# GpSimd setup of the mask and of the padding rows of the key and query stacks in a fused cross-attention and MoE kernel

A Trainium2 kernel in raw Bass, reviewed for correctness before it was run.

## The reference

~~~python
import numpy as np
import jax
import jax.numpy as jnp
def _softmax(x, axis=-1):
    return jax.nn.softmax(x, axis=axis)
def _gelu(x):
    return jax.nn.gelu(x, approximate=True)
def _silu(x):
    return jax.nn.silu(x)
def _sigmoid(x):
    return jax.nn.sigmoid(x)
def _layernorm(x, axis=-1, eps=1e-05):
    m = jnp.mean(x, axis=axis, keepdims=True)
    v = jnp.var(x, axis=axis, keepdims=True)
    return (x - m) / jnp.sqrt(v + eps)
def _scatter_add(tgt, idx, src, axis=0):
    return tgt.at[idx].add(src)
def _segment_sum(src, seg, n):
    return jax.ops.segment_sum(src, seg, n)
kernel_name = 'mk_xattn_ffn_d1_seqx_r8_21a750'
def setup_inputs(seed: int=0):
    np.random.seed(seed)
    _w = jnp.asarray
    def _rec_inputs():
        import jax
        import jax.numpy as jnp
        _rk = jax.random.key(seed)
        x = 7.22e-05 + 1 * jax.random.normal(jax.random.fold_in(_rk, 1), (16, 128, 256), jnp.float32)
        _lenS = 128 - jax.random.randint(jax.random.fold_in(_rk, 7), (16,), 0, max(1, 128 // 4) + 1, jnp.int32)
        _lenS2 = 128 - jax.random.randint(jax.random.fold_in(_rk, 8), (16,), 0, max(1, 128 // 4) + 1, jnp.int32)
        _ctx_2048P = jax.random.normal(jax.random.fold_in(_rk, 11), (16, 16, 256), jnp.float32)
        _ctx_2048c = jax.random.dirichlet(jax.random.fold_in(_rk, 511), 0.3 * jnp.ones((16,), jnp.float32), (16, 128))
        _ctx_2048t = jnp.einsum('bsk,bkd->bsd', _ctx_2048c, _ctx_2048P)
        _ctx_2048t = _ctx_2048t * jax.lax.rsqrt(jnp.mean(jnp.square(_ctx_2048t)) + 1e-12) * 0.953939
        ctx_2048 = 4.13588e-05 + 0.999923 * (_ctx_2048t + 0.3 * jax.random.normal(jax.random.fold_in(_rk, 611), (16, 128, 256), jnp.float32))
        return (x, ctx_2048)
    x, ctx_2048 = _rec_inputs()
    def _L0_xattn_setup():
        import jax, jax.numpy as jnp
        import numpy as np
        import math
        EMBED = 256
        HEADS = 32
        GROUPS = 8
        GROUP_HEADS = HEADS // GROUPS
        HEAD_DIM = EMBED // HEADS
        B, S = (4, 128)
        key = jax.random.key(seed)
        ks = jax.random.split(key, 8)
        sc = 0.02
        return {'q': jax.random.normal(ks[0], (B, S, EMBED), jnp.float32), 'k': jax.random.normal(ks[1], (B, S, EMBED), jnp.float32), 'v': jax.random.normal(ks[2], (B, S, EMBED), jnp.float32), 'Wq': jax.random.normal(ks[3], (EMBED, EMBED), jnp.float32) * sc, 'Wk': jax.random.normal(ks[4], (GROUPS * HEAD_DIM, EMBED), jnp.float32) * sc, 'Wv': jax.random.normal(ks[5], (GROUPS * HEAD_DIM, EMBED), jnp.float32) * sc, 'Wfc': jax.random.normal(ks[6], (EMBED, EMBED), jnp.float32) * sc, 'bfc': jnp.zeros((EMBED,), jnp.float32)}
    _L0_xattn_all = _L0_xattn_setup()
    _L0_xattn_in = {k: v for k, v in _L0_xattn_all.items() if k in ('Wq', 'Wk', 'Wv', 'Wfc', 'bfc')}
    del _L0_xattn_all
    def _L0_ffn_setup():
        import jax, jax.numpy as jnp
        import numpy as np
        TOP_K = 4
        key = jax.random.key(seed)
        ks = jax.random.split(key, 8)
        B, S, D, E, H, HS = (2, 256, 256, 16, 128, 512)
        scaled = lambda k, shape, fan: jax.random.normal(k, shape, jnp.float32) * fan ** (-0.5)
        return {'x': jax.random.normal(ks[0], (B, S, D), jnp.float32), 'w_router': scaled(ks[1], (D, E), D), 'we1': scaled(ks[2], (E, D, H), D), 'we3': scaled(ks[3], (E, D, H), D), 'we2': scaled(ks[4], (E, H, D), H), 'ws1': scaled(ks[5], (D, HS), D), 'ws3': scaled(ks[6], (D, HS), D), 'ws2': scaled(ks[7], (HS, D), HS)}
    _L0_ffn_all = _L0_ffn_setup()
    _L0_ffn_in = {k: v for k, v in _L0_ffn_all.items() if k in ('w_router', 'we1', 'we3', 'we2', 'ws1', 'ws3', 'ws2')}
    del _L0_ffn_all
    return {'x': x, 'ctx_2048': ctx_2048, 'L0_xattn_Wq': _L0_xattn_in['Wq'], 'L0_xattn_Wk': _L0_xattn_in['Wk'], 'L0_xattn_Wv': _L0_xattn_in['Wv'], 'L0_xattn_Wfc': _L0_xattn_in['Wfc'], 'L0_xattn_bfc': _L0_xattn_in['bfc'], 'L0_ffn_w_router': _L0_ffn_in['w_router'], 'L0_ffn_we1': _L0_ffn_in['we1'], 'L0_ffn_we3': _L0_ffn_in['we3'], 'L0_ffn_we2': _L0_ffn_in['we2'], 'L0_ffn_ws1': _L0_ffn_in['ws1'], 'L0_ffn_ws3': _L0_ffn_in['ws3'], 'L0_ffn_ws2': _L0_ffn_in['ws2']}
def reference(x, ctx_2048, L0_xattn_Wq, L0_xattn_Wk, L0_xattn_Wv, L0_xattn_Wfc, L0_xattn_bfc, L0_ffn_w_router, L0_ffn_we1, L0_ffn_we3, L0_ffn_we2, L0_ffn_ws1, L0_ffn_ws3, L0_ffn_ws2):
    import jax
    import jax.numpy as jnp
    def _L0_xattn_ref(q, k, v, Wq, Wk, Wv, Wfc, bfc):
        import jax, jax.numpy as jnp
        import numpy as np
        import math
        EMBED = 256
        HEADS = 32
        GROUPS = 8
        GROUP_HEADS = HEADS // GROUPS
        HEAD_DIM = EMBED // HEADS
        B, S = (4, 128)
        N, S_, _ = q.shape
        qh = (q @ Wq.T).reshape(N, S_, HEADS, HEAD_DIM).transpose(0, 2, 1, 3)
        kh = (k @ Wk.T).reshape(N, S_, GROUPS, HEAD_DIM).transpose(0, 2, 1, 3)
        vh = (v @ Wv.T).reshape(N, S_, GROUPS, HEAD_DIM).transpose(0, 2, 1, 3)
        kh = jnp.repeat(kh, GROUP_HEADS, axis=1)
        vh = jnp.repeat(vh, GROUP_HEADS, axis=1)
        score = jnp.einsum('bhqd,bhkd->bhqk', qh, kh) / math.sqrt(HEAD_DIM)
        attn = jax.nn.softmax(score, axis=-1)
        out = jnp.einsum('bhqk,bhkd->bhqd', attn, vh)
        out = out.transpose(0, 2, 1, 3).reshape(N, S_, EMBED)
        return out @ Wfc.T + bfc
    def _L0_ffn_ref(x, w_router, we1, we3, we2, ws1, ws3, ws2):
        import jax, jax.numpy as jnp
        import numpy as np
        TOP_K = 4
        B, S, D = x.shape
        T = B * S
        E = w_router.shape[1]
        xt = x.reshape(T, D)
        probs = jax.nn.softmax(xt @ w_router, axis=-1)
        top_w, top_i = jax.lax.top_k(probs, TOP_K)
        top_w = top_w / jnp.sum(top_w, axis=-1, keepdims=True)
        cw = jnp.zeros((T, E), xt.dtype).at[jnp.arange(T)[:, None], top_i].add(top_w)
        g = jax.nn.silu(jnp.einsum('td,edh->teh', xt, we1)) * jnp.einsum('td,edh->teh', xt, we3)
        g = g * cw[:, :, None]
        moe_out = jnp.einsum('teh,ehd->td', g, we2)
        shared = jax.nn.silu(xt @ ws1) * (xt @ ws3) @ ws2
        k = TOP_K
        out = shared / (k + 1) + moe_out * (k / (k + 1))
        return out.reshape(B, S, D)
    x = x + _L0_xattn_ref(_layernorm(x, axis=-1), ctx_2048, ctx_2048, L0_xattn_Wq, L0_xattn_Wk, L0_xattn_Wv, L0_xattn_Wfc, L0_xattn_bfc)
    x = x + _L0_ffn_ref(_layernorm(x, axis=-1), L0_ffn_w_router, L0_ffn_we1, L0_ffn_we3, L0_ffn_we2, L0_ffn_ws1, L0_ffn_ws3, L0_ffn_ws2)
    return x
_drawn_inputs = setup_inputs
def setup_inputs(seed=0):
    import zlib
    import numpy as np
    out = dict(_drawn_inputs(seed))
    spreads = {'L0_xattn_bfc': (0.0, 0.1)}
    factors = {'L0_xattn_Wq': 8.0, 'L0_xattn_Wk': 8.0}
    for name, (base, spread) in spreads.items():
        noise = np.random.default_rng([zlib.crc32(name.encode()), seed]).standard_normal(out[name].shape)
        drawn = base * np.exp(spread * noise) if base else spread * noise
        out[name] = jnp.asarray(drawn.astype(out[name].dtype))
    for name, factor in factors.items():
        out[name] = (out[name] * factor).astype(out[name].dtype)
    return out
~~~

## The kernel before

This version failed with a data race:

~~~text
RaceCondition: Serialization hazard (Pool instruction with Q7 core 6 writing SBUF partitions 96-111 then Pool instruction with Q7 core 0 writing SBUF partitions 96-111): the earlier instruction is Pool instruction #10 and engine Pool is only synchronized with Pool instructions through #9 when the current instruction issues; two Q7 cores both reading, or both writing, the same 16 SBUF partitions at the same time can corrupt data and hang the Pool engine (seen on trn2 hardware). Make the Pool engine wait for the earlier instruction's completion before it issues the current one.
Earlier instruction:
I-830 :  PL TensorScalarAffineSelect wait:S[part_ones]>=2 out=[dt.float32@in_part_set:[[12, 128], [1, 12]]] in=[R[Pool_zero], dt.float32@in_part_set:[[12, 128], [1, 12]]] base=7 pattern=[[32, 3], [8, 4]] channel_multiplier=-1 compare_op=AluOpType.is_ge fill_value=nan  update:S[part_made]++1
Current instruction:
I-833 :  PL Memset out=[dt.float32@ks0_set+98304:[[1024, 32], [1, 1024]]] mode=Const constant=0  update:S[ks_zero]++1
~~~

Parts that the change does not touch are left out, as marked.

~~~python
import concourse.bass as bass
from concourse import mybir
from contextlib import ExitStack
P = 128
D = 256
KC = D // P
NB = 16
S = 128
T = NB * S
HD = 8
GROUPS, GH = 8, 4
HEADS = GROUPS * GH
QUADS = 4
HALVES = GROUPS // QUADS
PARTS = 3
GROUP_ROWS = QUADS * HD
ROWS = PARTS * GROUP_ROWS
SCALE = 1.0 / HD ** 0.5
EPS = 1e-5
CH = 512
NC = T // CH
CT = CH // P
E = 16
TOP = 4
SHARED = 4
UNITS = SHARED + E
WU = 3 * D
EARLY = 6
QCOLS = HALVES * GH * S
STACKS = 4
PAIRS = GROUPS // 2
PR = PAIRS
QR = 2
VW = 32
GR = 3
LATE = 3
def build(nc, x, ctxT, WqT, WkT, WvT, WfcT, bfc, wr, W, out):
    f32, f32r, f16, bf16 = mybir.dt.float32, mybir.dt.float32r, mybir.dt.float16, mybir.dt.bfloat16
    ALU, ACT, AX = mybir.AluOpType, mybir.ActivationFunctionType, mybir.AxisListType.X
    q_dram = nc.dram_tensor("q_scratch", [ROWS, HALVES * GH, T], f32, kind="Internal").ap()
# ... lines 41 to 45 left out
    with ExitStack() as ctx:
        def sb(name, shape, dt, where=ctx):
            return where.enter_context(nc.sbuf_tensor(name, shape, dt))
        def sem(name):
            return ctx.enter_context(nc.semaphore(name))
# ... lines 51 to 65 left out
        with att:
# ... lines 67 to 90 left out
            O = sb("O", [P, D], f32, att)
            OT = sb("OT", [P, KC, P], f32, att)
# ... lines 93 to 116 left out
        def banks(shapes):
            with ExitStack() as here:
                return [here.enter_context(nc.psum_tensor(name, shape, f32)) for name, shape in shapes]
# ... lines 120 to 136 left out
        ks_zero, ks_ready, ks_made = sem("ks_zero"), sem("ks_ready"), sem("ks_made")
        part_ones, part_made = sem("part_ones"), sem("part_made")
        dve_steps = sem("dve_steps")
        warm_made, var_made, root_made = sem("warm_made"), sem("var_made"), sem("root_made")
# ... lines 141 to 158 left out
        ghi_made, glo_made, down_done = sem("ghi_made"), sem("glo_made"), sem("down_done")
        y_made, yT_psum, final, stored = sem("y_made"), sem("yT_psum"), sem("final"), sem("stored")
        class Steps:
            def __init__(self, eng, s):
                self.eng, self.s, self.n = eng, s, 0
            def link(self, ins):
                ins.then_inc(self.s, 1)
                self.n = self.n + 1
                self.eng.wait_ge(self.s, self.n)
        def known(v):
            return isinstance(v, int)
        def wait(eng, s, v):
            if not known(v) or v > 0:
                eng.wait_ge(s, v)
        def batches(eng, body):
            body(0, 0, 0)
            with eng.Fori(0, (NB - STACKS) // STACKS) as i:
                for u in range(1, STACKS + 1):
                    body(STACKS * i + u, u % STACKS, i + u // STACKS)
            for b in range(NB - STACKS + 1, NB):
                body(b, b % STACKS, b // STACKS)
        CUTS = ((0, 1), (2, 3), (4, 5), ())
        Q_PART, K_PART = (0, 1, 0), (0, 0, 1)
        def first(b):
            return known(b) and b == 0
        def last(b):
            return known(b) and b == NB - 1
        def slot_after(slot, turn, by):
            return (slot + by) % STACKS, turn + (slot + by) // STACKS
        def exists(b):
            return not known(b) or 0 <= b < NB
        STACKED = 16 * PARTS * HALVES
        def g_slot_used(n, u):
            return n - (GR - 1) if u >= GR else n - (UNITS % GR) + 1 if u < UNITS % GR else n - (UNITS % GR) - GR + 1
        block = ctx.enter_context(nc.Block())
        @block.sync
        def _(sp):
            sp.dma_start(cT[:, :, 0:CH], ctx_t[:, :, 0:CH]).then_inc(ctx_in[0], 16)
            for c in range(NC):
                sp.dma_start(xres[:, c * CT:(c + 1) * CT, :], x_t[:, c * CT:(c + 1) * CT, :]).then_inc(x_in[c], 16)
            def load_stack(b, slot):
                sp.dma_start(qs[slot][0:ROWS, :].bitcast(f32).rearrange("p (g t) -> p g t", t=S),
                             q_dram.rearrange("p g (b t) -> p g b t", t=S)[:, :, bass.ds(b, 1), :]
                             .rearrange("p g b t -> p g (b t)")).then_inc(stack_in[slot], 16)
            def store(c, part):
                for half in range(HALVES):
                    sp.dma_start(q_dram[part * GROUP_ROWS:(part + 1) * GROUP_ROWS, half * GH:(half + 1) * GH,
                                        c * CH:(c + 1) * CH].rearrange("r j t -> j r t"),
                                 qhl[c % QR][:, half, Q_PART[part], :].bitcast(f32)).then_inc(stacked[c], 16)
            def load_row(b, slot):
                sp.wait_ge(row_made, b + 1)
                sp.dma_start(qs[slot][ROWS:ROWS + QUADS, :].bitcast(f32), mrow[slot][:].bitcast(f32))\
                  .then_inc(row_in[slot], 16)
            for c in range(NC):
                if c == NC - 1:
                    sp.wait_ge(fill_made, STACKS)
                    load_row(0, 0)
                sp.wait_ge(q_hi_made, HALVES * (c + 1))
                for part in (0, 2):
                    store(c, part)
                sp.wait_ge(q_lo_made, HALVES * (c + 1))
                store(c, 1)
                if c == 0:
                    sp.wait_ge(stacked[0], STACKED)
                    for b in range(STACKS):
                        load_stack(b, b)
            def sp_batch(b, slot, turn):
                if not first(b):
                    load_row(b, slot)
                if first(b):
                    for c in range(1, NC):
                        sp.wait_ge(stacked[c], STACKED)
                elif exists(b + STACKS - 1):
                    sp.wait_ge(st_psum, PAIRS * b)
                    load_stack(b + STACKS - 1, (slot + STACKS - 1) % STACKS)
            batches(sp, sp_batch)
            for c in range(NC):
                sp.wait_ge(final, 2 * (c + 1))
                sp.dma_start(out_t[:, c * CT:(c + 1) * CT, :], xres[:, c * CT:(c + 1) * CT, :]).then_inc(stored, 16)
            sp.wait_ge(stored, 16 * NC)
        @block.scalar
        def _(act):
            act.dma_start(wk[:], weight_view(WkT)).then_inc(wk_in, 16)
            act.dma_start(wv[:], weight_view(WvT)).then_inc(wv_in, 16)
            act.dma_start(wq[:], weight_view(WqT)).then_inc(wq_in, 16)
            for c in range(1, NC):
                act.dma_start(cT[:, :, c * CH:(c + 1) * CH], ctx_t[:, :, c * CH:(c + 1) * CH]).then_inc(ctx_in[c], 16)
            act.dma_start(bias[:], bfc.partition_broadcast(P)).then_inc(bias_in, 16)
            act.dma_start(wfc[:], weight_view(WfcT)).then_inc(wfc_in, 16)
            act.dma_start(wr_raw[:], weight_view(wr)).then_inc(wr_in, 16)
            def roots(c, bs):
                act.wait_ge(var_made, c + 1)
                act.activation(root[:, bs], var[:, bs], ACT.Sqrt).then_inc(root_made, 1)
            act.wait_ge(warm_made, 1)
            act.activation(warm[:], warm[:], ACT.Sqrt)
            def high_k(c, half):
                act.wait_ge(k_psum, HALVES * c + half + 1)
                act.activation(kst[0:ROWS, half, c * CH:(c + 1) * CH], psK[:], ACT.Copy).then_inc(k_hi_made, 1)
            for c in range(NC):
                if c == 0:
                    roots(0, slice(0, CT))
                high_k(c, 0)
                act.wait_ge(xT_psum, c + 1)
                wait(act, q_psum, 2 * c)
                act.activation(xT[:], psT[:], ACT.Copy).then_inc(xT_made, 1)
                high_k(c, 1)
                if c + 1 < NC:
                    roots(c + 1, slice((c + 1) * CT, (c + 2) * CT))
                for half in range(HALVES):
                    act.wait_ge(q_psum, 2 * c + half + 1)
                    if half == 0 and c >= QR:
                        act.wait_ge(stacked[c - QR], STACKED)
                    act.activation(qhl[c % QR][:, half, 0, :], psQ[half][:], ACT.Copy).then_inc(q_hi_made, 1)
            def act_oT(b):
                act.wait_ge(oT_psum, b + 1)
                act.activation(OT[:].rearrange("p k t -> p (k t)"), psM[:, 0:D], ACT.Copy).then_inc(oT_made, 1)
            def act_batch(b, slot, turn):
                for p in range(PAIRS):
                    n, r = PAIRS * b + p, p
                    if p == 3 and not first(b):
                        act_oT(b - 1)
                    act.wait_ge(st_psum, n + 1)
                    wait(act, pv_done, n - PR + 1)
                    act.activation(phi[r][:], psST[p % 2][:], ACT.Exp, scale=SCALE).then_inc(phi_made, 1)
                    wait(act, plo_made, n - PR + 1)
                    act.activation(p32[r][:], psST[p % 2][:], ACT.Exp, scale=SCALE).then_inc(p32_made, 1)
            batches(act, act_batch)
            act_oT(NB - 1)
            roots(NC, slice(0, NB))
            def high_x2(c):
                act.wait_ge(x2_psum, c + 1)
                for k in range(KC):
                    act.activation(x2hi[:, k, c * CH:(c + 1) * CH], x2_banks[c % 2][k][:], ACT.Copy)\
                       .then_inc(x2_hi_made, 1)
            def silu(n, u):
                act.wait_ge(up_done, n + 1)
                wait(act, glo_made, n - 1)
                act.activation(h[u % 2][:], psH[u % 2][:], ACT.Silu).then_inc(silu_done, 1)
            def high_g(n, u):
                act.wait_ge(prod_done, n + 1)
                wait(act, down_done, g_slot_used(n, u))
                act.activation(ghi[u % GR][:], h[u % 2][:], ACT.Copy).then_inc(ghi_made, 1)
            high_x2(0)
            high_x2(1)
            silu(0, 0)
            high_x2(2)
            high_g(0, 0)
            high_x2(3)
            silu(1, 1)
            high_g(1, 1)
            for c in range(NC):
                act.wait_ge(logitsT_psum, c + 1)
                act.activation(logitsT[c], psC[c % 2][0:2 * E, :], ACT.Copy)\
                   .then_inc(logitsT_made, 1)
            act.wait_ge(shifted, 1)
            act.activation(pr[:], lg[:], ACT.Exp).then_inc(exps, 1)
            for u in range(2, SHARED):
                silu(u, u)
                high_g(u, u)
            for c in range(NC):
                act.wait_ge(cwT_psum, c + 1)
                act.activation(cwT[:, c * CH:(c + 1) * CH], psC[c % 2][0:2 * E, :], ACT.Copy).then_inc(cwT_made, 1)
            def act_y(c):
                act.wait_ge(down_done, UNITS * (c + 1))
                for m in range(KC):
                    act.activation(ysb[m], psY[m][:], ACT.Copy).then_inc(y_made, 1)
            def act_chunk(c):
                for u in range(SHARED if first(c) else 0, UNITS):
                    silu(UNITS * c + u, u)
                    high_g(UNITS * c + u, u)
                    if u == 1:
                        act_y(c - 1)
            act_chunk(0)
            with act.Fori(1, NC) as c:
                act_chunk(c)
            act_y(NC - 1)
        @block.gpsimd
        def _(pool):
            pool.memset(ident[:], 0.0).then_inc(ident_zero, 1)
            pool.wait_ge(ident_zero, 1)
            pool.affine_select(out=ident[:], in_=ident[:], compare_op=ALU.not_equal, fill=1.0, base=0,
                               pattern=[[-1, P]], channel_multiplier=1).then_inc(ident_made, 1)
            def load_raw(u):
                wait(pool, w_lo, u - 1)
                pool.dma_start(raw[u % 2][:], W[u]).then_inc(raw_in[u % 2], 16)
            def cut_lo(u):
                pool.wait_ge(w_hi, u + 1)
                pool.tensor_tensor(Wu[u][:, 1, :], raw[u % 2][:], Wu[u][:, 0, :].bitcast(f32), ALU.subtract)\
                    .then_inc(w_lo, 1)
                if u + 2 < UNITS:
                    load_raw(u + 2)
            pool.memset(in_part[:], 1.0).then_inc(part_ones, 1)
            pool.wait_ge(part_ones, 1)
            pool.affine_select(out=in_part[:], in_=in_part[:], compare_op=ALU.is_ge, fill=0.0, base=0,
                               pattern=[[-GROUP_ROWS, PARTS], [-HD, QUADS]], channel_multiplier=1).then_inc(part_ones, 1)
            pool.wait_ge(part_ones, 2)
            pool.affine_select(out=in_part[:], in_=in_part[:], compare_op=ALU.is_ge, fill=0.0, base=HD - 1,
                               pattern=[[GROUP_ROWS, PARTS], [HD, QUADS]], channel_multiplier=-1).then_inc(part_made, 1)
            load_raw(0)
            load_raw(1)
            for slot in range(STACKS):
                rows = ks[slot][ROWS:P, :, :, :].rearrange("p q h t -> p q (h t)")
                pool.memset(ks[slot][ROWS:P, :, :, :].bitcast(f32), 0.0).then_inc(ks_zero, 1)
                pool.memset(qs[slot][ROWS:P, :].bitcast(f32), 0.0).then_inc(fill_made, 1)
                pool.wait_ge(ks_zero, slot + 1)
                pool.wait_ge(fill_made, slot + 1)
                pool.affine_select(out=rows, in_=rows.bitcast(f32), compare_op=ALU.not_equal, fill=-1.0, base=0,
                                   pattern=[[-1, QUADS], [0, HALVES * S]], channel_multiplier=1).then_inc(ks_ready, 1)
                pool.wait_ge(ks_ready, slot + 1)
            pool.wait_ge(bias_in, 16)
            for c in range(NC):
                pool.wait_ge(xn_made, CT * (c + 1))
                here = xres[:, c * CT:(c + 1) * CT, :]
                pool.tensor_tensor(here, here, bias[:].unsqueeze(1).broadcast_to([P, CT, D]), ALU.add)\
                    .then_inc(bias_added, 1)
                for u in CUTS[c]:
                    cut_lo(u)
            def pool_batch(b, slot, turn):
                for p in range(PAIRS):
                    n, r = PAIRS * b + p, p
                    pool.wait_ge(p32_made, n + 1)
                    wait(pool, pv_done, n - PR + 1)
                    pool.tensor_tensor(plo[r][:], p32[r][:], phi[r][:], ALU.subtract).then_inc(plo_made, 1)
            batches(pool, pool_batch)
            pool.wait_ge(x1_made, NB)
            pool.memset(sel[:].bitcast(f32), 0.0).then_inc(sel_zero, 1)
            for part in range(2):
                pool.wait_ge(sel_zero, part + 1)
                pool.affine_select(out=sel[:], in_=sel[:].bitcast(f32), compare_op=ALU.not_equal, fill=1.0,
                                   base=-E * part, pattern=[[-1, E], [0, P]], channel_multiplier=1)\
                    .then_inc(sel_zero if part == 0 else sel_made, 1)
            for u in range(EARLY, UNITS):
                cut_lo(u)
        @block.vector
        def _(dve):
            steps = Steps(dve, dve_steps)
            def make_rstd(times, bs):
                dve.tensor_scalar(var[:, bs], mv[:, bs, 1], EPS, None, ALU.add).then_inc(var_made, 1)
                dve.wait_ge(root_made, times)
                steps.link(dve.reciprocal(rstd[:, bs], root[:, bs]))
                steps.link(dve.tensor_tensor(newton[:, bs], rstd[:, bs], rstd[:, bs], ALU.mult))
                steps.link(dve.tensor_tensor(newton[:, bs], newton[:, bs], var[:, bs], ALU.mult))
                steps.link(dve.tensor_scalar(newton[:, bs], newton[:, bs], -0.5, 1.5, ALU.mult, ALU.add))
                steps.link(dve.tensor_tensor(rstd[:, bs], rstd[:, bs], newton[:, bs], ALU.mult))
            def cut_hi(u):
                dve.wait_ge(raw_in[u % 2], 16 * (u // 2 + 1))
                dve.tensor_copy(Wu[u][:, 0, :], raw[u % 2][:]).then_inc(w_hi, 1)
            def normed(to, b):
                return dve.tensor_scalar(to, xres[:, b, :], mv[:, b, 0:1], rstd[:, b:b + 1], ALU.subtract, ALU.mult)
            def maximum(b, g, slot):
                dve.wait_ge(s_psum, GROUPS * b + g + 1)
                if g == 0:
                    wait(dve, maxT_psum, b - STACKS + 2)
                dve.tensor_reduce(mx[slot][:, :, g // GH, g % GH], psS[g % 2][:].rearrange("p (q t) -> p q t", q=QUADS),
                                  AX, ALU.max).then_inc(max_made, 1)
            def max_row(b, slot):
                dve.wait_ge(maxT_psum, b + 1)
                dve.tensor_copy(mrow[slot][:], psM[0:HEADS, 0:P]).then_inc(row_made, 1)
            def first_maxima(i):
                for g in (2 * i, 2 * i + 1):
                    maximum(0, g, 0)
            dve.memset(V3[:, :, :, 3 * HD:3 * HD + 1], 1.0)
            dve.memset(warm[:], 1.0).then_inc(warm_made, 1)
            steps.link(dve.memset(minus_hi[:], 0.0))
            dve.memset(minus_hi[2 * GROUP_ROWS:ROWS, :], -1.0)
            def norm_x(c):
                bs = slice(c * CT, (c + 1) * CT)
                dve.wait_ge(x_in[c], 16)
                for b in range(bs.start, bs.stop):
                    ins = dve.bn_stats(stats[:, b, :], xres[:, b, :])
                steps.link(ins)
                for b in range(bs.start, bs.stop):
                    ins = dve.bn_aggr(mv[:, b, :], stats[:, b, :])
                steps.link(ins)
                make_rstd(c + 1, bs)
                wait(dve, xT_psum, c)
                for t in range(CT):
                    normed(xn[:, t, :], c * CT + t).then_inc(xn_made, 1)
            def keys_lo(c, half):
                here = kst[0:ROWS, half, c * CH:(c + 1) * CH]
                dve.wait_ge(k_hi_made, HALVES * c + half + 1)
                dve.scalar_tensor_tensor(here, here.bitcast(f32), minus_hi[0:ROWS, :], psK[:], ALU.mult, ALU.add)\
                   .then_inc(k_lo_made, 1)
            def block_keys(b, slot):
                for quad in range(QUADS):
                    ins = dve.tensor_scalar(ks[slot][0:ROWS, quad, :, :],
                                            kst[0:ROWS, :, bass.ds(b * S, S)].bitcast(f32),
                                            own[0:ROWS, quad:quad + 1], None, ALU.mult)
                ins.then_inc(ks_made, 1)
            def values_cut(c):
                dve.wait_ge(v_psum, c + 1)
                vps = psV[:, 0:CT, :].rearrange("p t (g d) -> p t g d", g=GROUPS)
                part = [V3[:, c * CT:(c + 1) * CT, :, HD * i:HD * (i + 1)] for i in range(3)]
                steps.link(dve.tensor_copy(part[0], vps))
                steps.link(dve.tensor_tensor(vres[:], vps, part[0], ALU.subtract))
                steps.link(dve.tensor_copy(part[1], vres[:]))
                steps.link(dve.tensor_tensor(vres[:], vres[:], part[1], ALU.subtract))
                dve.tensor_copy(part[2], vres[:]).then_inc(v_made, 1)
            def maxima_in(c, i):
                if c == NC - 1:
                    first_maxima(i)
            norm_x(0)
            dve.wait_ge(part_made, 1)
            dve.tensor_reduce(own[:], in_part[:].rearrange("p s q -> p q s"), AX, ALU.add)
            for c in range(NC):
                keys_lo(c, 0)
                maxima_in(c, 0)
                maxima_in(c, 1)
                values_cut(c)
                maxima_in(c, 2)
                keys_lo(c, 1)
                maxima_in(c, 3)
                if c + 1 < NC:
                    norm_x(c + 1)
                else:
                    max_row(0, 0)
                for half in range(HALVES):
                    dve.wait_ge(q_hi_made, HALVES * c + half + 1)
                    if half == 0 and c >= QR:
                        dve.wait_ge(stacked[c - QR], STACKED)
                    dve.tensor_tensor(qhl[c % QR][:, half, 1, :], psQ[half][:], qhl[c % QR][:, half, 0, :].bitcast(f32),
                                      ALU.subtract).then_inc(q_lo_made, 1)
                if c == 1:
                    dve.wait_ge(k_lo_made, HALVES)
                    dve.wait_ge(ks_ready, STACKS)
                    for b in range(STACKS):
                        block_keys(b, b)
                for u in CUTS[c]:
                    cut_hi(u)
            def combine(b, half):
                dve.wait_ge(pv_done, PAIRS * b + 2 * half + 2)
                wait(dve, half_made, 2 * b + half)
                dve.reciprocal(rden[:], psO[:, :, 3 * HD])
                dve.tensor_reduce(osum[:], psO[:, :, 0:3 * HD].rearrange("p h (s d) -> p h d s", s=3), AX, ALU.add)\
                   .then_inc(o_read, 1)
                dve.wait_ge(o_read, 2 * b + half + 1)
                if half == 0:
                    wait(dve, oT_psum, b)
                dve.tensor_tensor(O[:, half * P:(half + 1) * P].rearrange("p (h d) -> p h d", d=HD), osum[:],
                                  rden[:].unsqueeze(2).broadcast_to([P, HEADS // 2, HD]), ALU.mult)\
                   .then_inc(half_made, 1)
            def residual(b):
                dve.wait_ge(fc_done, b + 1)
                here = xres[:, bass.ds(b, 1), :].rearrange("p b d -> p (b d)")
                dve.tensor_tensor(here, psM[:, D:2 * D], here, ALU.add).then_inc(x1_made, 1)
                dve.wait_ge(x1_made, b + 1)
                dve.bn_stats(stats[:, bass.ds(b, 1), :].rearrange("p b s -> p (b s)"), here)
            def dve_batch(b, slot, turn):
                one_on, two_on, three_on = ((slot + i) % STACKS for i in (1, 2, 3))
                if exists(b + 1):
                    for g in (4, 5):
                        maximum(b + 1, g, one_on)
                if not first(b) and exists(b + 3):
                    dve.wait_ge(st_psum, PAIRS * b)
                    block_keys(b + 3, three_on)
                if exists(b + 1):
                    for g in (6, 7):
                        maximum(b + 1, g, one_on)
                if not first(b):
                    combine(b - 1, 1)
                if exists(b + 1):
                    max_row(b + 1, one_on)
                if exists(b + 2):
                    for g in range(4):
                        maximum(b + 2, g, two_on)
                if not first(b):
                    residual(b - 1)
                combine(b, 0)
            for g in range(4):
                maximum(1, g, 1)
            dve.wait_ge(bias_added, NC)
            batches(dve, dve_batch)
            combine(NB - 1, 1)
            residual(NB - 1)
            steps.link(dve.tensor_copy(newton[:], rstd[:]))
            def products(n, u):
                hu = h[u % 2][:]
                dve.wait_ge(silu_done, n + 1)
                dve.wait_ge(gate_done, n + 1)
                if u < SHARED:
                    dve.scalar_tensor_tensor(hu, hu, 1.0 / (TOP + 1), psG[u % 2][:], ALU.mult, ALU.mult)\
                       .then_inc(prod_done, 1)
                else:
                    steps.link(dve.tensor_tensor(hu, hu, psG[u % 2][:], ALU.mult))
                    dve.tensor_tensor(hu, hu, psC[u % 2][:], ALU.mult).then_inc(prod_done, 1)
            def low_g(n, u):
                dve.wait_ge(ghi_made, n + 1)
                wait(dve, down_done, g_slot_used(n, u))
                dve.tensor_tensor(glo[u % GR][:], h[u % 2][:], ghi[u % GR][:].bitcast(f32), ALU.subtract)\
                   .then_inc(glo_made, 1)
            def norm_x2(c):
                wait(dve, x2_psum, c - 1)
                for t in range(CT):
                    normed(xn2[c % 2][:, t, :], c * CT + t).then_inc(xn_made, 1)
            def low_x2(c):
                for k in range(KC):
                    dve.wait_ge(x2_hi_made, KC * c + k + 1)
                    here = slice(c * CH, (c + 1) * CH)
                    dve.tensor_tensor(x2lo[:, k, here], x2_banks[c % 2][k][:], x2hi[:, k, here].bitcast(f32),
                                      ALU.subtract).then_inc(x2_lo_made, 1)
            for b in range(NB):
# ... lines 560 to 867 left out
def kernel(x, ctx_2048, L0_xattn_Wq, L0_xattn_Wk, L0_xattn_Wv, L0_xattn_Wfc, L0_xattn_bfc, L0_ffn_w_router,
# ... lines 869 to 891 left out
    for name, v in arrays.items():
        v = np.ascontiguousarray(v)
        given[f"in_{name}"] = v
        args[name] = nc.dram_tensor(f"in_{name}", v.shape, mybir.dt.from_np(v.dtype), kind="ExternalInput").ap()
    out = nc.dram_tensor("out_0", (T, D), mybir.dt.float32, kind="ExternalOutput").ap()
# ... lines 897 to 900 left out
~~~

## The change

The GpSimd engine builds an identity, then a [128, 12] group mask `in_part` from a memset and two affine selects. It then clears rows 96 to 127 of four key stacks and four query stacks and writes the -1 pattern that subtracts the row maximum inside the score matmul. The version makes GpSimd wait for its own last mask instruction before it starts on the padding rows. The mask and the padding rows go through different Q7 cores for the same partitions, so the wait orders the two.

~~~diff
--- before.py
+++ after.py
@@ -355,8 +355,9 @@
             pool.affine_select(out=in_part[:], in_=in_part[:], compare_op=ALU.is_ge, fill=0.0, base=HD - 1,
                                pattern=[[GROUP_ROWS, PARTS], [HD, QUADS]], channel_multiplier=-1).then_inc(part_made, 1)
             load_raw(0)
             load_raw(1)
+            pool.wait_ge(part_made, 1)
             for slot in range(STACKS):
                 rows = ks[slot][ROWS:P, :, :, :].rearrange("p q h t -> p q (h t)")
                 pool.memset(ks[slot][ROWS:P, :, :, :].bitcast(f32), 0.0).then_inc(ks_zero, 1)
                 pool.memset(qs[slot][ROWS:P, :].bitcast(f32), 0.0).then_inc(fill_made, 1)
~~~

## The check

The check is the build for the chip, then a run in the instruction-level simulator with its race detector on. The run must end, and the outputs must be finite and agree with the reference within bounds. The ways it can end:

A. it passes
B. a data race: two accesses to the same memory (SBUF, PSUM or DRAM) that nothing orders, a PSUM bank conflict among them
C. a semaphore race: a wait that different increments can meet, or an increment or clear that is not ordered with a wait and can change what the wait sees
D. deadlock or hang: instructions wait on each other for ever, whether the build finds the cycle, the simulator stops, or the run times out
E. NaN or inf turns up in an output or on the way
F. wrong values: finite, but they differ from the reference by more than the check allows
G. a read of memory that was never written or still holds another tile's data, or an access out of bounds
H. the build refuses the kernel: no space, an operand or instruction that the hardware rules do not allow, or a check of the builder such as low-precision accumulation
I. the chip stops the program with an error

## The review, before the run

**Most at risk: which Q7 core touches which partitions.** The reported pair was the last select on `in_part`, where core 6 handles partitions 96-111, and the memset of `ks[slot][ROWS:P, ...]`. That memset starts at partition 96, so core 0 handles 96-111. The Trainium skill, "GPSIMD Engine Reference", states that consecutive Pool instructions do not order the cores and that a wait on the producer's semaphore does.

The select carries `.then_inc(part_made, 1)`, its only increment, and `pool.wait_ge(part_made, 1)` now stands before the slot loop. In the old report, the wait on `part_ones` 2 counted as synchronised through #9. A wait met only by #10 should therefore cover #10 and everything before it, including the select on `ident`, which Pool itself never waits for.

**Remaining Pool sequence.** The whole gpsimd block is visible.
- Inside a slot, both memsets and the select start at partition 96 and cover 32 partitions, so cores 0 and 1 keep the same partitions. The two memsets write different tensors. The select waits for `ks_zero` and `fill_made` at slot+1.
- Between slots, `pool.wait_ge(ks_ready, slot + 1)` closes each trip.
- Going back to full-width work is the mirror hazard, with core 0 and then core 6 on 96-111. The last trip waits for `ks_ready` 4, after `fill_made` 4, before the first bias add. Safe.
- The bias add works on 128 partitions by its shapes. `cut_lo` and `plo` slice no partitions and should keep the same core map. `sel` should span 32 rows from partition 0 (its declaration is hidden), which are cores 0 and 1 on their own partitions.
- The two `load_raw` DMAs sat between the reported instructions and were not flagged themselves.

**Deadlock.** The new wait depends only on an earlier instruction of the same queue. That instruction needs `part_ones` 2, reached by the memset and the first select. Both raw loads are issued before the wait, so `cut_hi(0)` on DVE is not held back.

**Semaphore counts.**
- `part_made` has one increment and two waits, both for 1.
- `ks_zero`, `fill_made` and `ks_ready` each reach 4. SP waits for `fill_made` 4 and DVE for `ks_ready` 4.
- `sel_zero` goes 1, 2, and then `sel_made` takes the last select.
- `stacked[c]` receives 3 parts × 2 halves × 16 = 96 = `STACKED`.
- `batches` visits 0, then 1 to 12 in three trips, then 13 to 15.

**Buffers in flight.** `load_raw(u)` waits for `w_lo` u-1, which `cut_lo(u-2)` raises. That cut had waited for DVE's read through `w_hi`. `load_stack(b+3)` reuses the slot of batch b-1 and waits for `st_psum` 4b. For b = 13 to 15, `load_row` reuses slots of batches 9 to 11, covered by the last wait, `st_psum` 48.

**Values.** The mask keeps p between 32s+8q and 32s+8q+7, so `own` sums to one quad per row below 96. `minus_hi` is read after later linked DVE steps. `keys_lo` gives the high part of the key on rows 0-63 and the residue on rows 64-95. The rows from 96 hold -1 on the diagonal and 0 elsewhere, and the four `mrow` rows line up with the quads. Every padding row is written before use. The change alters no value.

**Least trust.** The earlier run stopped very early, at the first padding memset, so the rest of the program has no evidence from that run. The TensorE stream and the end of the DVE stream are not shown. The doubtful place there is `psM`: it holds the maxima, the transposed output and the output projection in one bank, with DVE and ACT both reading it. Nothing visible contradicts the order, but the PE waits that enforce it are hidden. A late race or a tolerance miss is what could still surface.

Chances: A 77%, B 9%, C 2%, D 3%, E 1%, F 5%, G 1%, H 1%, I 1%.

Forecast: A.

## The result

The version passed the check.

## Why

The earlier run decides the central point. It stopped with "engine Pool is only synchronized with Pool instructions through #9 when the current instruction issues". The earlier instruction of the pair was Pool #10, the second select on `in_part`. The current one was the first memset of a key stack's padding rows. The version with one added wait passed, so that wait closed the reported pair and nothing later tripped the detector.

**Why two cores met on one range.** `in_part` spans 128 partitions, so its partitions 96-111 fall to core 6. `ks[slot][ROWS:P, :, :, :]` starts at partition 96, and the report gives that range to core 0. The tensors differ, but the hazard is about the 16 partitions, so disjoint buffers do not help.

**What orders them now.** The select raises `part_made`, which has no other increment in the printed code. `pool.wait_ge(part_made, 1)` stands before `for slot in range(STACKS):`. The earlier Pool instructions on `ident` and `in_part` are covered too: each core works through its own queue in order, and an instruction completes only when all eight cores are done.

A wait on `part_ones` at 2 in that place would have changed nothing. The first select raises that value, and the failing select already waited for it ("wait:S[part_ones]>=2"). A wait for `part_made` at 2 would have hung Pool, with one increment in all. Neither was run.

**Inside the loop.** Both memsets and the select of a trip cover partitions 96-127, so the core map stays the same. The select reads what the key memset wrote, behind `pool.wait_ge(ks_zero, slot + 1)`. The trip ends with `pool.wait_ge(ks_ready, slot + 1)`.

**Leaving the loop.** The bias add is 128 partitions wide, so the map shifts back and core 6 takes 96-111 after core 0. The fourth trip's `ks_ready` wait at 4 stands before it. The select behind that value waited for `fill_made` and `ks_zero` at 4, so both memsets are covered as well. Dropping the wait at the end of the loop would leave this turn open to the same kind of report, by this reading of the core map (not run).

**No new cycle.** The new wait depends only on earlier Pool work. `load_raw(0)` and `load_raw(1)` are issued ahead of it, so DVE's first `cut_hi` calls are not held back by it.

**Values.** The added line touches no data. The two selects keep p from 32s+8q to 32s+8q+7, which makes `own` pick one quad per row below 96. The padding rows get -1 on the diagonal. SP waits for `fill_made` at `STACKS` before its first `load_row`, so the clear cannot land on top of a loaded maximum row.

**Not settled.** The pass shows that the whole program met the bounds, not by what margin. No run leaves out a single wait of the slot loop, so which of them the detector needs is unknown. The TensorE stream and the end of the DVE stream are left out, so TensorE's side of the order on `psM` rests on the pass alone.

## On a chip

The Trainium skill, "GPSIMD Engine Reference", asks for a wait on the producer's completion semaphore where a Pool instruction reads partitions that another core wrote just before. The tool message asks Pool to wait for the earlier instruction's completion where two cores write the same 16 partitions, and says that this was "seen on trn2 hardware", so the added wait should hold there too. No chip run is shown: the accuracy of the activation functions there and the timing of the hidden streams stay open.

## The review in hindsight

The forecast was right. The deciding step was to read the report's "through #9" as the effect of the wait for `part_ones` at 2, and to conclude that a wait met only by #10 moves the synchronised point past it. The review then looked for the mirror hazard, from 32-partition work at row 96 back to full-width work, and closed it with the `ks_ready` wait at 4.

It also checked that the new wait hangs on nothing outside Pool's own queue and that `part_made` has one increment.

It kept 9 percent for another race, mainly over `psM`, because the PE waits are not printed. That was a fair reserve, since the earlier run gave no evidence past its stop. No real flaw decided anything. For `plo` and `cut_lo` it said only that they "should keep the same core map", and for `sel` that it "should span 32 rows from partition 0", which was as far as the hidden declarations allow; the pass agrees.

## What to carry to other kernels

When GpSimd instructions, adjacent or not, start at different partitions and no wait orders them, work out which Q7 core serves each group of 16 partitions in each of them. The report above shows an instruction that starts at partition 96 putting core 0 on a range that core 6 serves in a full-width one. Check both turns, into the partial range and out of it, and check that the awaited value can be reached only once every instruction concerned has completed.
